# A change to a kernel

A Trainium2 kernel in Tile for eight cores. Each change is traced through the code before it is run; then its result is given, and at the end why.

## The inputs

From the reference program:

~~~python
kernel_name = 'mk_sandwich_d1_jaxref_r8_ac9704'
~~~

The reference program's inputs, by name, type and shape, before any split over the cores:

~~~text
L0_attn_x: bfloat16 [16, 512, 128]
L0_attn_Wq: bfloat16 [128, 512]
L0_attn_Wk: bfloat16 [128, 512]
L0_attn_Wv: bfloat16 [128, 512]
L0_attn_Wo: bfloat16 [512, 128]
L0_ffn_w1_w: bfloat16 [512, 128]
L0_ffn_w1_s: bfloat16 [512]
L0_ffn_w2_w: bfloat16 [512, 128]
L0_ffn_w2_s: bfloat16 [512]
L0_ffn_h1_w: bfloat16 [512, 512]
L0_ffn_h1_s: bfloat16 [512]
L0_ffn_h2_w: bfloat16 [512, 512]
L0_ffn_h2_s: bfloat16 [512]
L0_ffn_w3_w: bfloat16 [128, 512]
L0_ffn_w3_s: bfloat16 [128]
~~~

## The kernel

This version passes the check below.

~~~python
import numpy as np
import ml_dtypes
import concourse.bass as bass
import concourse.tile as tile
from concourse import mybir
BF = mybir.dt.bfloat16
F = mybir.dt.float32
AF = mybir.ActivationFunctionType
OP = mybir.AluOpType
GAMMA = 0.99
EPS = 1e-5
ACT_P = (
    (("As", 0), ("Ms", 0), ("A2", 0), ("Ms", 1)),
)
NB = 2
T = 512
def input_shard_spec():
    return {"L0_attn_x": (("core_a", "core_b", "hbm"), None, None)}
def _tables():
    p = np.arange(128)
    j = np.arange(4)
    eps2 = EPS * GAMMA ** (-2.0 * (2 * p[:, None] + 256 * (j // 2)[None, :] + (j % 2)[None, :]))
    ginv = GAMMA ** (-1.0 * (p[:, None] + 128 * j[None, :]))
    gt = np.broadcast_to(GAMMA ** np.arange(T)[None, :], (128, T))
    return np.ascontiguousarray(np.concatenate([eps2, ginv, gt], axis=1).astype(np.float32))
def kernel(tc, ins, outs):
    nc = tc.nc
    out = outs[0]
    x = ins["L0_attn_x"]
    tab_d = nc.inline_tensor(_tables(), name="ktab")
    from contextlib import ExitStack
    with ExitStack() as es:
        cp = es.enter_context(tc.sbuf_pool(name="const", bufs=1))
        wp = es.enter_context(tc.sbuf_pool(name="work", bufs=2))
        pp = es.enter_context(tc.psum_pool(name="pp", bufs=2))
        def sc_pair():
            return pp.tile([128, 1024], F, name="sc")
        def gn_bank(dt=F):
            return pp.tile([128, 512 if dt == F else 1024], dt, name="gn" if dt == F else "gnb", tag="gn", bufs=4)
        xn = cp.tile([128, NB, 2, 2, 128], BF, name="xn")
        tab = cp.tile([128, 8 + T], F, name="tab")
        wqkv = cp.tile([128, 3, 512], BF, name="wqkv")
        Wo = cp.tile([128, 4, 128], BF, name="Wo")
        xv = x.rearrange("b (h p j) d -> p b h j d", h=2, j=2)
        nc.sync.dma_start(out=xn[:, 0], in_=xv[:, 0])
        nc.scalar.dma_start(out=wqkv[:, 0], in_=ins["L0_attn_Wq"][:, :])
        nc.sync.dma_start(out=wqkv[:, 1], in_=ins["L0_attn_Wk"][:, :])
        nc.sync.dma_start(out=wqkv[:, 2], in_=ins["L0_attn_Wv"][:, :])
        nc.sync.dma_start(out=tab[:], in_=tab_d[:])
        nc.sync.dma_start(out=xn[:, 1], in_=xv[:, 1])
        raw = {}
        for n, ko, ki in (("w1", 4, 1), ("w2", 4, 1), ("h1", 4, 4), ("h2", 4, 4), ("w3", 1, 4)):
            w = cp.tile([128, ko, ki * 128], BF, name="raw_" + n)
            nc.sync.dma_start(out=w[:], in_=ins[f"L0_ffn_{n}_w"].rearrange("(k p) i -> p k i", p=128))
            sv = cp.tile([128, ko], BF, name="s_" + n)
            nc.sync.dma_start(out=sv[:], in_=ins[f"L0_ffn_{n}_s"].rearrange("(k p) -> p k", p=128))
            raw[n] = (w, sv, ko, ki)
        nc.sync.dma_start(out=Wo[:], in_=ins["L0_attn_Wo"].rearrange("(g p) d -> p g d", p=128))
        eps2 = tab[:, 0:4]
        ginv = tab[:, 4:8]
        gt = tab[:, 8:8 + T]
        eps1 = cp.tile([128, 4], F, name="eps1")
        nc.vector.memset(eps1[:], EPS)
        mhalf = cp.tile([128, 4], F, name="mhalf")
        nc.vector.memset(mhalf[:], -0.5)
        warm = cp.tile([128, 4], F, name="warm")
        nc.gpsimd.tensor_tensor(warm[:], eps1[:], mhalf[:], op=OP.pow)
        zero = cp.tile([128, 512], BF, name="zero")
        nc.vector.memset(zero[:], 0.0)
        ident = cp.tile([128, 128], BF, name="ident")
        m_le = cp.tile([128, 128], BF, name="m_le")
        m_lt = cp.tile([128, 128], BF, name="m_lt")
        m_bd = cp.tile([128, 128], BF, name="m_bd")
        for m in (ident, m_le, m_lt, m_bd):
            nc.vector.memset(m[:], 1.0)
        tri = dict(pattern=[[1, 128]], fill=0.0, base=0, channel_multiplier=-1)
        bd3 = m_bd[:].rearrange("p (b r) -> p b r", r=32)
        def build_ident():
            nc.gpsimd.affine_select(ident[:], ident[:], compare_op=OP.is_equal, **tri)
            nc.gpsimd.affine_select(m_le[:], m_le[:], compare_op=OP.is_ge, **tri)
        def build_masks():
            nc.gpsimd.affine_select(m_lt[:], m_lt[:], compare_op=OP.is_gt, **tri)
            nc.gpsimd.affine_select(bd3, bd3, pattern=[[-32, 4], [0, 32]], compare_op=OP.is_ge, fill=0.0, base=0, channel_multiplier=1)
            nc.gpsimd.affine_select(bd3, bd3, pattern=[[32, 4], [0, 32]], compare_op=OP.is_ge, fill=0.0, base=31, channel_multiplier=-1)
        wT = {}
        def prep_scale(n, k0, k1):
            w, sv, ko, ki = raw[n]
            for k in range(k0, k1):
                if n == "w2":
                    nc.vector.tensor_scalar(w[:, k], w[:, k], sv[:, k:k + 1], 0.5, op0=OP.mult, op1=OP.mult)
                else:
                    nc.vector.tensor_scalar(w[:, k], w[:, k], sv[:, k:k + 1], None, op0=OP.mult)
        def prep_tr(n, i0, per, eng):
            w, sv, ko, ki = raw[n]
            if n not in wT:
                wT[n] = cp.tile([128, ki, ko * 128], BF, name="T_" + n)
            ps = gn_bank(BF)
            for i in range(i0, i0 + per):
                for k in range(ko):
                    c = ((i - i0) * ko + k) * 128
                    nc.tensor.transpose(ps[:, c:c + 128], w[:, k, i * 128:(i + 1) * 128], ident[:])
            dst = wT[n][:, i0:i0 + per].rearrange("p a b -> p (a b)")
            if eng:
                nc.vector.tensor_copy(dst, ps[:, 0:512])
            else:
                nc.scalar.copy(dst, ps[:, 0:512])
        def all_prep():
            prep_scale("w1", 0, 4)
            prep_scale("w2", 0, 4)
            yield
            prep_tr("w1", 0, 1, 1)
            prep_scale("w3", 0, 1)
            yield
            prep_tr("w2", 0, 1, 0)
            prep_scale("h1", 0, 2)
            yield
            prep_tr("w3", 0, 4, 1)
            prep_scale("h1", 2, 4)
            yield
            for i in range(4):
                prep_tr("h1", i, 1, i % 2)
                prep_scale("h2", i, i + 1)
                yield
            for i in range(4):
                prep_tr("h2", i, 1, i % 2)
                yield
        def rstd_of(mv, eps_ap, name):
            r = wp.tile([128, 2], F, name=name)
            nc.gpsimd.tensor_tensor(r[:], mv[:, :, 1], eps_ap, op=OP.add)
            nc.gpsimd.tensor_tensor(r[:], r[:], mhalf[:, 0:2], op=OP.pow)
            return r
        def stats(src2, name):
            st = wp.tile([128, 2, 6], F, name=name + "_st")
            mv = wp.tile([128, 2, 2], F, name=name + "_mv")
            for j in range(2):
                nc.vector.bn_stats(st[:, j], src2[:, j])
            for j in range(2):
                nc.vector.bn_aggr(mv[:, j], st[:, j])
            return mv
        def normed(dst, src2, mv, r):
            for j in range(2):
                nc.vector.tensor_scalar(dst[:, j], src2[:, j], mv[:, j, 0:1], r[:, j:j + 1], op0=OP.subtract, op1=OP.mult)
        def norm_steps(src2, name, dst_view, gap):
            mv = stats(src2, name)
            r = rstd_of(mv, eps1[:, 0:2], name + "_r")
            for _ in range(gap):
                yield
            xh = wp.tile([128, 2, 128], BF, name=name + "_xh")
            normed(xh, src2, mv, r)
            if gap > 1:
                yield
            ps = gn_bank(BF)
            for j in range(2):
                nc.tensor.transpose(ps[:, j * 128:(j + 1) * 128], xh[:, j], ident[:])
            if gap:
                yield
            nc.vector.tensor_copy(dst_view, ps[:, 0:256].rearrange("d (j p) -> d j p", j=2))
        class Unit:
            def __init__(self, idx, b, h, gp, xT, oT, prev):
                self.b, self.h, self.gp, self.oT, self.prev = b, h, gp, oT, prev
                self.xT = xT[:, 256 * h:256 * h + 256]
                self.acts = ACT_P[idx % len(ACT_P)]
                self.gc = [slice((2 * gp + gl) * 128, (2 * gp + gl + 1) * 128) for gl in range(2)]
            def pT(self):
                out = []
                for w in range(2):
                    ps = gn_bank()
                    for gl in range(2):
                        nc.tensor.matmul(ps[:, gl * 256:(gl + 1) * 256], wqkv[:, w, self.gc[gl]], self.xT, start=True, stop=True, skip_group_check=True)
                    t = wp.tile([128, 512], BF, name="qk"[w] + "T", bufs=4)
                    nc.scalar.copy(t[:], ps[:])
                    out.append(t)
                self.qT, self.kT = out
            def pN(self):
                gb = ginv[:, 2 * self.h:2 * self.h + 2].unsqueeze(2).broadcast_to([128, 2, 256])
                cols = slice(self.gp * 256, self.gp * 256 + 256)
                pv = gn_bank()
                for i in range(2):
                    nc.tensor.matmul(pv[:, i * 256:(i + 1) * 256], self.xT[:, i * 128:(i + 1) * 128], wqkv[:, 2, cols], start=True, stop=True, skip_group_check=True)
                pt = gn_bank(BF)
                for w, src in ((1, self.kT), (0, self.qT)):
                    for gl in range(2):
                        for i in range(2):
                            o, c = w * 512 + i * 256 + gl * 128, (gl * 2 + i) * 128
                            nc.tensor.transpose(pt[:, o:o + 128], src[:, c:c + 128], ident[:])
                self.vn = wp.tile([128, 2, 256], BF, name="vn", bufs=5)
                for i in range(2):
                    nc.scalar.mul(self.vn[:, i], pv[:, i * 256:(i + 1) * 256], ginv[:, 2 * self.h + i:2 * self.h + i + 1])
                qk = wp.tile([128, 2, 2, 256], BF, name="qkn", bufs=5)
                nc.vector.tensor_copy(qk[:].rearrange("p w i d -> p (w i d)"), pt[:])
                self.qn, self.kn = qk[:, 0], qk[:, 1]
                self.kw = wp.tile([128, 2, 256], BF, name="kw", bufs=5)
                nc.gpsimd.tensor_tensor(self.kw[:], self.kn, gb, op=OP.mult)
            def state_mm(self, ps, src, names, i, first):
                for z, (lh, rh) in enumerate(names):
                    L, R = getattr(src, lh), getattr(src, rh)
                    for gl in range(2):
                        c = slice(gl * 128, (gl + 1) * 128)
                        o = (2 * z + gl) * 128
                        nc.tensor.matmul(ps[:, o:o + 128], L[:, i, c], R[:, i, c],
                                         start=(first and z == 0 and gl == 0), stop=True, skip_group_check=True)
            def state_evac(self, dst, ps, nz):
                nc.vector.tensor_tensor(dst, ps[:, 0:nz * 256].rearrange("p (z d) -> p z d", d=128),
                                        m_bd[:].unsqueeze(1).broadcast_to([128, 2 * nz, 128]), op=OP.mult)
            def state_a(self, names, tag):
                nz = len(names)
                ps = gn_bank()
                t = wp.tile([128, 2, 2 * nz, 128], BF, name=tag)
                if self.h == 1:
                    for i in range(2):
                        self.state_mm(ps, self.prev, names, i, i == 0)
                    self.state_evac(t[:, 0], ps, nz)
                return ps, t, names
            def state_b(self, part):
                ps, t, names = part
                self.state_mm(ps, self, names, 0, self.h == 0)
                self.state_evac(t[:, 1], ps, len(names))
                return t
            def scores(self, lT, rT, strict, nm, bufs):
                t = wp.tile([128, 4, 4, 128], BF, name=nm, bufs=bufs)
                for hp in range(2):
                    ps = sc_pair()
                    for s in range(4):
                        for h in (2 * hp, 2 * hp + 1):
                            c = (h % 2) * 512 + s * 128
                            nc.tensor.matmul(ps[:, c:c + 128],
                                             lT[32 * h:32 * h + 32, s * 128:(s + 1) * 128],
                                             rT[32 * h:32 * h + 32, s * 128:(s + 1) * 128],
                                             start=True, stop=True, skip_group_check=True)
                    bv = ps[:].rearrange("p (s t) -> p s t", t=128)
                    tv = t[:, 2 * hp:2 * hp + 2].rearrange("p h s t -> p (h s) t")
                    if (nm, hp) in self.acts:
                        nc.scalar.copy(tv, bv)
                        nc.gpsimd.affine_select(tv, tv, pattern=[[0, 8], [1, 128]],
                                                compare_op=OP.is_gt if strict else OP.is_ge,
                                                fill=0.0, base=0, channel_multiplier=-1)
                    else:
                        nc.vector.tensor_tensor(tv, bv, (m_lt if strict else m_le)[:].unsqueeze(1).broadcast_to([128, 8, 128]), op=OP.mult)
                return t
            def intra(self, bank, lh, mat):
                for s in range(4):
                    gl, il = s // 2, s % 2
                    for h in range(4):
                        c0 = gl * 128 + h * 32
                        nc.tensor.matmul(bank[32 * h:32 * h + 32, s * 128:(s + 1) * 128], lh[:, il, c0:c0 + 32], mat[:, h, s],
                                         start=False, stop=True, skip_group_check=True)
            def inter_slots(self):
                return [(gl, il, slice((2 * gl + il) * 128, (2 * gl + il + 1) * 128)) for il in ((1,) if self.h == 0 else (0, 1)) for gl in range(2)]
            def inter(self, bank, S, R, first):
                for n, (gl, il, c) in enumerate(self.inter_slots()):
                    nc.tensor.matmul(bank[:, c], S[:, il, gl], R[:, c], start=(first and n == 0), stop=True, skip_group_check=True)
            def sA(self):
                self.As = self.scores(self.kT, self.qT, False, "As", 3)
            def sM(self):
                self.Ms = self.scores(self.qT, self.kT, True, "Ms", 2)
            def sA2(self):
                self.A2 = self.scores(self.qT, self.wT, False, "A2", 2)
            def cs_a(self):
                self.pCS = self.state_a((("kn", "kw"), ("qn", "vn")), "CS")
            def cs_b(self):
                t = self.state_b(self.pCS)
                self.Ss, self.Cs = t[:, :, 0:2], t[:, :, 2:4]
            def g_a(self):
                self.pG = self.state_a((("kn", "Yn"),), "Gs")
            def g_b(self):
                self.Gs = self.state_b(self.pG)
            def w_inter(self):
                self.wb = gn_bank()
                self.inter(self.wb, self.Ss, self.qT, True)
            def w_intra(self):
                self.intra(self.wb, self.kw, self.As)
                self.wT = wp.tile([128, 512], BF, name="wT")
                nc.vector.tensor_tensor(self.wT[:].rearrange("p (g t) -> p g t", g=2), self.wb[:].rearrange("p (g t) -> p g t", g=2),
                                        gt[:, self.h * 256:self.h * 256 + 256].unsqueeze(1).broadcast_to([128, 2, 256]), op=OP.mult)
            def sY(self):
                yb = gn_bank()
                for n, (gl, il, c) in enumerate(self.inter_slots()):
                    nc.tensor.matmul(yb[:, (il * 2 + gl) * 128:(il * 2 + gl + 1) * 128], self.kT[:, c], self.Cs[:, il, gl],
                                     start=(n == 0), stop=True, skip_group_check=True)
                for s in range(4):
                    gl, il = s // 2, s % 2
                    for h in range(4):
                        c0 = gl * 128 + h * 32
                        nc.tensor.matmul(yb[:, il * 256 + c0:il * 256 + c0 + 32], self.Ms[:, h, s], self.vn[:, il, c0:c0 + 32],
                                         start=False, stop=True, skip_group_check=True)
                self.Yn = wp.tile([128, 2, 256], BF, name="Yn", bufs=5)
                nc.scalar.mul(self.Yn[:].rearrange("p i d -> p (i d)"), yb[:], -1.0)
            def o_inter(self):
                self.ob = gn_bank()
                self.inter(self.ob, self.Cs, self.wT, True)
                self.inter(self.ob, self.Gs, self.qT, False)
            def o_intra(self):
                self.intra(self.ob, self.Yn, self.As)
                self.intra(self.ob, self.vn, self.A2)
                nc.scalar.copy(self.oT[:, 2 * self.gp:2 * self.gp + 2].rearrange("p g t -> p (g t)"), self.ob[:])
        def post_steps(b, h, oT, send, gap):
            if gap > 1:
                yield
            ps = gn_bank()
            for j in range(2):
                for g in range(4):
                    nc.tensor.matmul(ps[:, j * 128:(j + 1) * 128],
                                     oT[:, g].rearrange("p (t j) -> p j t", j=2)[:, j], Wo[:, g],
                                     start=(g == 0), stop=(g == 3))
            y2 = wp.tile([128, 2, 128], F, name="y2")
            nc.scalar.copy(y2[:].rearrange("p j d -> p (j d)"), ps[:, 0:256])
            yield
            mv = stats(y2, "ln2")
            r = rstd_of(mv, eps2[:, 2 * h:2 * h + 2], "ln2_r")
            for _ in range(gap):
                yield
            yl = wp.tile([128, 2, 128], BF, name="yl")
            normed(yl, y2, mv, r)
            x2 = wp.tile([128, 2, 128], F, name="x2", bufs=3)
            nc.vector.tensor_tensor(x2[:], yl[:], xn[:, b, h], op=OP.add)
            x2T = wp.tile([128, 256], BF, name="x2T")
            yield
            yield from norm_steps(x2, "ln3", x2T[:].rearrange("d (j p) -> d j p", j=2), gap)
            yield
            h0 = wp.tile([128, 4, 256], BF, name="h0")
            flat = lambda ap: ap.rearrange("p a t -> p (a t)")
            for k2 in range(2):
                p1, p2 = gn_bank(), gn_bank()
                for nm, p in (("w1", p1), ("w2", p2)):
                    for kk in range(2):
                        k = 2 * k2 + kk
                        nc.tensor.matmul(p[:, kk * 256:(kk + 1) * 256], wT[nm][:, 0, k * 128:(k + 1) * 128], x2T[:], start=True, stop=True, skip_group_check=True)
                g = wp.tile([128, 512], BF, name="gate")
                nc.scalar.activation(g[:], p1[:], AF.Tanh, scale=0.5)
                sg = wp.tile([128, 512], BF, name="silu")
                nc.vector.scalar_tensor_tensor(sg[:], g[:], 1.0, p1[:], op0=OP.add, op1=OP.mult)
                nc.vector.tensor_tensor(flat(h0[:, 2 * k2:2 * k2 + 2]), p2[:], sg[:], op=OP.mult)
                yield
            cur = h0
            for n in ("h1", "h2"):
                nx = wp.tile([128, 4, 256], BF, name="act_" + n)
                for k2 in range(2):
                    p = gn_bank()
                    for kk in range(2):
                        k = 2 * k2 + kk
                        for i in range(4):
                            nc.tensor.matmul(p[:, kk * 256:(kk + 1) * 256], wT[n][:, i, k * 128:(k + 1) * 128], cur[:, i], start=(i == 0), stop=(i == 3), skip_group_check=True)
                    nc.scalar.activation(flat(nx[:, 2 * k2:2 * k2 + 2]), p[:], AF.Gelu)
                    yield
                cur = nx
            if gap > 1:
                yield
            ps = gn_bank()
            for j in range(2):
                for i in range(4):
                    nc.tensor.matmul(ps[:, j * 128:(j + 1) * 128], cur[:, i, j * 128:(j + 1) * 128], wT["w3"][:, i],
                                     start=(i == 0), stop=(i == 3))
            y2 = wp.tile([128, 2, 128], F, name="y2")
            nc.scalar.copy(y2[:].rearrange("p j d -> p (j d)"), ps[:, 0:256])
            yield
            mv = stats(y2, "ln4")
            r = rstd_of(mv, eps1[:, 0:2], "ln4_r")
            for _ in range(gap):
                yield
            yl = wp.tile([128, 2, 128], BF, name="yl4")
            normed(yl, y2, mv, r)
            final = cp.tile([128, 2, 128], BF, name=f"final{b}{h}")
            nc.vector.tensor_tensor(final[:], yl[:], x2[:], op=OP.add)
            for _ in range(gap):
                yield
            send(2 * b + h, final)
        every = [cp.tile([128, 8, 256], BF, name=f"every{k}") for k in range(4)]
        ov = out.rearrange("(r b) (h p j) d -> p b h r (j d)", b=NB, h=2, j=2)
        def send(k, final):
            cc.remote_dma_broadcast_einops(every[k][:], final[:].rearrange("p j d -> p (j d)"), remote_sem=cc.sems[k], repeat="R p f -> S p R f")
        def store(k):
            cc.wait_inc(cc.sems[k], 16, acquire=[every[k][:]])
            for r in range(0, 8, 4):
                nc.sync.dma_start(out=ov[:, k // 2, k % 2, r:r + 4], in_=every[k][:, r:r + 4])
        xTs = [wp.tile([128, T], BF, name="xT") for _ in range(NB)]
        oTs = [wp.tile([128, 4, 256], BF, name="oT", bufs=4) for _ in range(4)]
        U = []
        for idx in range(8):
            b, h, gp = idx // 4, (idx // 2) % 2, idx % 2
            U.append(Unit(idx, b, h, gp, xTs[b], oTs[2 * b + h], U[idx - 2] if h else None))
        def ln1(b, h, gap):
            return norm_steps(xn[:, b, h], "ln1", xTs[b][:, 256 * h:256 * h + 256].rearrange("d (p j) -> d j p", j=2), gap)
        lanes = []
        def warm_pe(n):
            wm = gn_bank()
            for _ in range(n):
                nc.tensor.matmul(wm[:], zero[:, 0:128], zero[:], start=True, stop=True)
        def point(k=1):
            for _ in range(k):
                for ln in list(lanes):
                    if next(ln, "end") == "end":
                        lanes.remove(ln)
        def ln1_rest():
            for b, h in ((0, 1), (1, 0), (1, 1)):
                yield from ln1(b, h, 2)
                yield
        ET = mybir.EngineType
        with tc.collective(replica_groups=[list(range(8))], shared_outs=[e[:] for e in every], sems=4) as cc:
            rate = [(1, 1, 1, 1, 1, 1)] * 2 + [(0, 1, 0, 1, 0, 1)] * 6
            with tc.manual_schedule(engines={ET.PE, ET.Activation, ET.DVE, ET.Pool}):
                build_ident()
                warm_pe(10)
                for _ in ln1(0, 0, 0):
                    pass
                build_masks()
                lanes.append(ln1_rest())
                U[0].pT()
                U[0].pN()
                point()
                U[1].pT()
                U[0].sA()
                point()
                U[1].pN()
                point()
                U[0].sM()
                point()
                U[0].cs_a()
                U[0].cs_b()
                for n in range(8):
                    if n == 0:
                        lanes.append(all_prep())
                    has1, has2 = n + 1 < 8, n + 2 < 8
                    if has1:
                        U[n + 1].sA()
                    U[n].w_inter()
                    if n > 0:
                        U[n - 1].o_inter()
                    U[n].w_intra()
                    point(rate[n][0])
                    if n > 0:
                        U[n - 1].o_intra()
                    if n in (2, 4, 6):
                        lanes.append(post_steps((n - 2) // 4, (n // 2 - 1) % 2, oTs[n // 2 - 1], send, 2))
                    if has1:
                        U[n + 1].cs_a()
                    if has2:
                        U[n + 2].pT()
                    point(rate[n][1])
                    if has1:
                        U[n + 1].sM()
                    U[n].sY()
                    if has1:
                        U[n + 1].cs_b()
                    point(rate[n][2])
                    U[n].g_a()
                    point(rate[n][3])
                    U[n].sA2()
                    point(rate[n][4])
                    U[n].g_b()
                    if has2:
                        U[n + 2].pN()
                    point(rate[n][5])
                U[7].o_inter()
                U[7].o_intra()
            lanes.append(post_steps(1, 1, oTs[3], send, 1))
            while lanes:
                point()
            for k in range(4):
                store(k)
~~~

## The check

Each version is built for the chip and then run in the instruction-level simulator with its race detector on. The run must end, and the outputs must be finite and agree with the reference within bounds. A version can fail by a data race, a semaphore race, a deadlock, NaN or inf, wrong values, a read of memory that it has not written, or a refusal by the build. The simulator fills memory that was never written with NaN and refuses most reads of bytes that still belong to an earlier tile. Tile gives a tile its slot at its first write; tiles of one tag take their slots in the order in which the code first writes them, while other ready work may be reordered; a deadlock over slots is found when the kernel is built.

## Change 1, to the kernel above

~~~diff
--- before.py
+++ after.py
@@ -396,7 +396,7 @@
                 yield
         ET = mybir.EngineType
         with tc.collective(replica_groups=[list(range(8))], shared_outs=[e[:] for e in every], sems=4) as cc:
-            rate = [(1, 1, 1, 1, 1, 1)] * 2 + [(0, 1, 0, 1, 0, 1)] * 6
+            rate = [(1, 1, 1, 1, 1, 1)] * 2 + [(0, 0, 0, 0, 0, 0)] * 6
             with tc.manual_schedule(engines={ET.PE, ET.Activation, ET.DVE, ET.Pool}):
                 build_ident()
                 warm_pe(10)
~~~

### Trace

1. The diff has one hunk, one line. In `rate`, the entries for n = 2..7 go from `(0, 1, 0, 1, 0, 1)` to six zeros. `point(0)` runs no trip, so no lane advances during n = 2..7. Lanes touched: `ln1_rest`, `all_prep` and the first three `post_steps`. No shape, semaphore or operand changes. Only the code position of lane work moves, and with it the first-write order in the tags `x2` (3 slots), `gn` (4 PSUM slots), `y2`, `yl` and others.

2. Is `ln1_rest` finished before its consumers? Four points run before the loop, then six in n=0 and six in n=1, which makes 16. With gap 2, `norm_steps` yields 2+1+1 = 4 times, then its final `tensor_copy` runs and `ln1_rest` yields once. That is five advances per call, so the xT copies land at points 5, 10 and 15. `U[2].pT()` runs in n=0 after point 5, `U[4].pT()` in n=2 and `U[6].pT()` in n=4. All bytes are written first, so this closes.

3. Are the weights prepared? `all_prep` is appended at n=0 and gets 12 advances. Its yields are 1 (w1, w2 scale), 2, 3, 4 (w1, w2, w3 transposes), 5..8 (h1) and 9..12 (h2). Advance 12 executes `prep_tr("h2", 3, ...)`. Every `wT` entry exists and is written. The generator stays in `lanes` and ends at the first tail point without further work.

4. The first three posts are appended at n = 2, 4, 6 and never advanced in the loop. `oT` has `bufs=4` with four tiles, so waiting keeps no slot from anyone. At the tail, `lanes` is [all_prep, p0, p1, p2, p3], with p0..p2 at gap 2 and p3 at gap 1. All four posts start from their first statement.

5. Advances for p3: 1 Wo and y2; 2 ln2 stats; 3 yl and x2; 4 ln3 stats; 5 ln3 transpose; 6 x2T; 7, 8 h0; 9, 10 h1; 11, 12 h2; 13 w3 and y2; 14 ln4 stats; 15 `final`; 16 send. Advances for p0..p2: 2 Wo and y2; 5 yl and x2; 6 ln3 stats; 8 ln3 xh; 9 transpose; 10 x2T; 11, 12 h0; 13..16 h1, h2; 18 w3; 21 `final`; 23 send.

6. Do the three `x2` slots suffice? The tile is last read by `nc.vector.tensor_tensor(final[:], yl[:], x2[:], op=OP.add)`. First-write order is p3 (tail point 3), then p0, p1, p2 (point 5). The fourth, p2's, needs one of the earlier three released, so it needs a `final` of p3, p0 or p1. In code these stand at points 15 and 21. Ready work may be reordered, so lateness in code alone is not a failure; the tag orders decide.

7. Can p3 reach `final` without p2's x2? Its w3 product needs `ps = gn_bank()` at point 13, and its h1 banks come at points 9 and 10. At point 9 the list order is p0, p1, p2, p3, so p2's ln3 `ps = gn_bank(BF)` is first written in code before p3's h1 bank. Both have tag `gn`, whose first writes keep code order. Therefore p3's h1 bank waits until p2's transpose writes its bank.

8. p2's transpose reads `xh`, which `normed` computes from p2's x2. That x2 waits for a slot held by p3, p0 or p1. p3's `final` waits for its w3 bank, which sits behind p2's transpose bank. The cycle closes. p0 and p1 offer no way out: their h0 banks at point 11 also stand after p2's bank at point 9 in tag `gn`.

9. Does the old rate have the same shape? There p0 receives 3 points for each n = 2..7, 18 in all, and reaches `final` on advance 21, tail point 3. p0 precedes p3 in the list, and p3's x2 is written later in that same point. A slot is freed by work earlier in code, so three slots fit; the old version has no such cycle.

10. Other two-slot tags: the `y2` and `yl` tiles of the first stage are released by p0..p3's own normed and x2 adds, and they add no escape from step 8. The stores and `cc.sems` are unchanged.

11. Data dependence and initialization hold in steps 2 and 3. The one fault is the slot cycle between `x2` and `gn`. It follows from tag order alone, whatever the scheduler does with other work. The forecast is a deadlock found at build.

Verdict before the run: it deadlocks (chance of passing: 4 in 100).

### Result

The version deadlocked.

~~~text
concourse.bass_interp.DeadlockException: Deadlock detected!
Tile x2_2036 (needed by I-2037, InstTensorTensor from kernel.py::315) is waiting for a slot of tag 'x2' (without tag= or offset=, a tile's tag is its name) of pool 'work' (bufs=3); all of that tag's slots are held by x2_2009, x2_2024, x2_2030.
If the tiles on a line above must be live at the same time, raise bufs= for their tag or give some of them another tag.
Core 0, ins I-2065, InstBNStats from kernel.py::136 deadlocked waiting for instruction I-2037, InstTensorTensor from kernel.py::315 to complete in instruction I-2065
Core 0, ins I-2066, InstBNStats from kernel.py::136 deadlocked waiting for instruction I-2037, InstTensorTensor from kernel.py::315 to complete in instruction I-2066
Core 0, ins I-2067, InstBNStatsAggregate from kernel.py::138 deadlocked waiting for instruction I-2065, InstBNStats from kernel.py::136 to complete in instruction I-2067
Core 0, ins I-2068, InstBNStatsAggregate from kernel.py::138 deadlocked waiting for instruction I-2066, InstBNStats from kernel.py::136 to complete in instruction I-2068
Core 0, ins I-2070, InstTensorTensor from kernel.py::129 deadlocked waiting for instruction I-2067, InstBNStatsAggregate from kernel.py::138 to complete in instruction I-2070
Core 0, ins I-2070, InstTensorTensor from kernel.py::129 deadlocked waiting for instruction I-2068, InstBNStatsAggregate from kernel.py::138 to complete in instruction I-2070
Core 0, ins I-2071, InstTensorTensor from kernel.py::130 deadlocked waiting for instruction I-2070, InstTensorTensor from kernel.py::129 to complete in instruction I-2071
Core 0, ins I-2092, InstTensorScalarPtr from kernel.py::142 deadlocked waiting for instruction I-2067, InstBNStatsAggregate from kernel.py::138 to complete in instruction I-2092
Core 0, ins I-2092, InstTensorScalarPtr from kernel.py::142 deadlocked waiting for instruction I-2071, InstTensorTensor from kernel.py::130 to complete in instruction I-2092
[cut]
~~~

## Trying a fix

Steps 6 to 8 found it: x2_2036 is p2's tile, needed by I-2037, and x2_2009, x2_2024, x2_2030 belong to p3, p0, p1. The repair must finish a post before later posts claim its slots; a larger x2 alone leaves x2T (two slots) in the same cycle.

~~~diff
--- before.py
+++ after.py
@@ -454,6 +454,7 @@
                 U[7].o_intra()
             lanes.append(post_steps(1, 1, oTs[3], send, 1))
-            while lanes:
-                point()
+            for ln in lanes:
+                for _ in ln:
+                    pass
             for k in range(4):
                 store(k)
~~~

Each lane now runs to its end in code before the next begins: all_prep, then p0 to p3. The fourth x2 stands after p0's `final`, and each reuse of y2, x2T or gn stands after the last use of the tile that it replaces, so no slot cycle remains. Space is unchanged, the zero rates stay, and the sends run in order 0 to 3 on every core. The remaining risk is a race in the freely scheduled tail, which is small. Chance of passing: 94 in 100.

The patched version passed the check.

The run confirms that draining the lanes one after another removes the deadlock with the zero rates kept; the patched version was not run on a chip. The patch cures the fault for the check and gives up the posts' interleaving in code. "must finish a post" is too strong: enough slots for `x2`, `x2T`, `h0` and `act_h1` could also serve. That a larger `x2` alone would leave a cycle in `x2T` is read from the code, not run.

## Why change 1 failed

The deciding rule is given with the check: tiles of one tag are first written in code order. A tile may therefore wait for a slot whose release stands later in code only if that release needs nothing queued behind the waiter. Before the change, a long-lived tile of `post_steps` had its last use in code before the tag ran short. Sequential draining restores that order for every tag of the tail.

On a chip. The build stops while the instructions are being ordered, so no program exists and nothing reaches a chip.

The trace in hindsight. The cause is the right one, and steps 7 and 8 decided it. Recounted, 16 points before n = 2, 12 advances of `all_prep`, `x2` at points 3 and 5, `final` at 15 and 21, and 18 loop points for p0 under the old rate all hold. Step 1 wrongly counts `ln1_rest` among the lanes touched: it ends at point 16, before n = 2.

Step 10 passes over `x2T`, `h0` and `act_h1`, which have two slots for four tiles each, so "The one fault" in step 11 is likely too narrow. p2's `x2T` needs the slot of p0 or p1, whose last reads stand at point 12, behind p2's h0 banks at point 11. `h0` and `act_h1` repeat the pattern: p0's last reads stand at points 14 and 16, behind p2's banks at points 13 and 15. No run tested these further cycles alone. The message settles that the fourth `x2` never gets a slot; the `gn` link remains a reading of code order. The patched version ends them all, since each post stands whole in code before the next.

To carry over. When a change shifts interleaved generators so that more of them are in flight at once, count the live tiles of each long-lived tag against its `bufs`, and check whether each holder's release needs a slot of another tag that stands later in code than the waiter's own.
